# A change to a kernel

A Trainium2 kernel in raw Bass for eight cores. Each change is traced through the code before it is run; then its result is given, and at the end why.

## The inputs

From the reference program:

~~~python
kernel_name = 'mk_sandwich_d1_jaxref_1024_ee0b01'
def setup_inputs(seed: int = 0):
    np.random.seed(seed)
    _w = jnp.asarray
    def _L0_attn_setup():
        import jax, jax.numpy as jnp
        import numpy as np
        DIM = 1024
        def _circ_conv(x, key):
            D = x.shape[-1]
            return jnp.fft.irfft(jnp.fft.rfft(x, axis=-1) * jnp.fft.rfft(key), n=D, axis=-1)
        def _circ_corr(x, key):
            D = x.shape[-1]
            return jnp.fft.irfft(jnp.fft.rfft(x, axis=-1) * jnp.conj(jnp.fft.rfft(key)), n=D, axis=-1)
        key = jax.random.key(seed)
        k0, k1, k2 = jax.random.split(key, 3)
        B, T, D = (4, 2048, DIM)
        x = jax.random.normal(k0, (B, T, D), dtype=jnp.float32)
        bind_key = jax.random.normal(k1, (D,), dtype=jnp.float32) * 0.02
        unbind_key = jax.random.normal(k2, (D,), dtype=jnp.float32) * 0.02
        gate = jnp.ones((1,), dtype=jnp.float32)
        decay = jnp.asarray(0.9, dtype=jnp.float32)
        return {'x': x, 'bind_key': bind_key, 'unbind_key': unbind_key, 'gate': gate, 'decay': decay}
    _L0_attn_in = _L0_attn_setup()
    def _L0_ffn_setup():
        import jax, jax.numpy as jnp
        import numpy as np
        DIM = 1024
        HIDDEN = 3072
        SCALE = 1.0 / 127.0
        def _dequant(w_int, dtype):
            return w_int.astype(dtype) * jnp.asarray(SCALE, dtype)
        key = jax.random.key(seed)
        k_x, k_g, k_u, k_d = jax.random.split(key, 4)
        x = jax.random.normal(k_x, (4, 2048, DIM), dtype=jnp.float32)
        w_gate = jax.random.randint(k_g, (HIDDEN, DIM), -127, 128, dtype=jnp.int32)
        w_up = jax.random.randint(k_u, (HIDDEN, DIM), -127, 128, dtype=jnp.int32)
        w_down = jax.random.randint(k_d, (DIM, HIDDEN), -127, 128, dtype=jnp.int32)
        return {'x': x, 'w_gate': w_gate, 'w_up': w_up, 'w_down': w_down}
    _L0_ffn_in = _L0_ffn_setup()
    _d = {
        "L0_attn_x": _L0_attn_in["x"],
        "L0_attn_bind_key": _L0_attn_in["bind_key"],
        "L0_attn_unbind_key": _L0_attn_in["unbind_key"],
        "L0_attn_gate": _L0_attn_in["gate"],
        "L0_attn_decay": _L0_attn_in["decay"],
        "L0_ffn_w_gate": _L0_ffn_in["w_gate"],
        "L0_ffn_w_up": _L0_ffn_in["w_up"],
        "L0_ffn_w_down": _L0_ffn_in["w_down"],
    }
    _x0 = _d["L0_attn_x"]
    _d["L0_attn_x"] = jax.random.normal(jax.random.fold_in(jax.random.key(seed), 1), (8, 2048, 1024), dtype=_x0.dtype)
    del _x0
    return _d
~~~

## The kernel

This version passes the check below. Parts that the changes do not touch are left out, as marked.

~~~python
import itertools
import numpy as np
from contextlib import ExitStack
import concourse.bass as bass
import concourse.mybir as mybir
from concourse.bass_utils import run_bass_kernel_spmd
F32 = mybir.dt.float32
F16 = mybir.dt.float16
BF16 = mybir.dt.bfloat16
I32 = mybir.dt.int32
AF = mybir.ActivationFunctionType
ALU = mybir.AluOpType
TN = 16
ND = 8
NH = 24
NSLOT = 4
EPS = 1e-5
INV_D = 1.0 / 1024.0
INV127 = 1.0 / 127.0
UPS = INV127 * INV127
SLOTS = [(e, c) for c in range(2) for e in range(NSLOT)] + [(e, c) for e in range(NSLOT, 16) for c in range(2)]
UP_END = {e: max(n for n, (f, c) in enumerate(SLOTS) if f == e) for e in range(16)}
SCAN = {16 + 24 * (ch - 2) + d: (ch, d) for ch in (2, 3) for d in range(ND)}
RETR = {25 + 24 * (t // 4 - 2) + 4 * (t % 4) - (t == 15): t for t in range(8, 16)}
X1 = {s + 2: t for s, t in RETR.items()}
LN2 = {s + 3: t for s, t in RETR.items()}
STAT = {16 + 2 * i: 12 + i for i in range(4)}
XHAT = {24 + 4 * i: 12 + i for i in range(4)}
FOLD = {26 + 4 * i: 12 + i for i in range(4)}
TSUM = {41 + 2 * i: i for i in range(4)}
X2 = {s + 4: t for s, t in RETR.items() if t < 14}
TURN = {s + 7: t for s, t in RETR.items() if t < 14}
X2T2 = {s + 8: t for s, t in RETR.items() if t < 13}
ORD_OUT = [tuple(t for j in range(4) for t in (8 * hf + 4 + j, 8 * hf + j)) for hf in range(2)]
class Sig:
    def __init__(self, sem, step, at, counting):
        self.sem, self.step, self.at, self.n, self.counting = sem, step, at, 0, counting
    def up(self, *item):
        self.n += self.step
        self.at[item] = self.n
        return self.sem, self.step
    def __getitem__(self, item):
        item = item if isinstance(item, tuple) else (item,)
        return self.sem, self.at.get(item, self.step) if self.counting else self.at[item]
def build_nc():
    at = {}
    program(at, True)
    return program(at, False)
def wslot(e):
    return e % 4 if e < 12 else e % 3
def wprev(e):
    return max((f for f in range(e) if wslot(f) == wslot(e)), default=None)
def program(at, counting):
    nc = bass.Bass("TRN2", target_bir_lowering=False)
    xin = nc.dram_tensor("xin", [TN, 128, 1024], F32, kind="ExternalInput")
    hki = nc.dram_tensor("hki", [128, 789], F32, kind="ExternalInput")
    csti = nc.dram_tensor("csti", [128, 256], F16, kind="ExternalInput")
    csei = nc.dram_tensor("csei", [128, 384], F16, kind="ExternalInput")
    cspi = nc.dram_tensor("cspi", [128, 512], F16, kind="ExternalInput")
    idni = nc.dram_tensor("idni", [128, 128], F16, kind="ExternalInput")
    scai = nc.dram_tensor("scai", [128, 2], F32, kind="ExternalInput")
    wgu = nc.dram_tensor("wgu", [NH, 128, 2048], I32, kind="ExternalInput")
    wdt = nc.dram_tensor("wdt", [128, NH * 1024], I32, kind="ExternalInput")
    xsp = nc.dram_tensor("xsp", [TN, 128, 1024], F32)
    out = nc.dram_tensor("out", [TN, 128, 1024], F32, kind="ExternalOutput")
    es = ExitStack()
    def sig(name, step=1):
        return Sig(es.enter_context(nc.semaphore("s_" + name)), step, at.setdefault(name, {}), counting)
    def dsig(name):
        return sig(name, 16)
    top = [16512]
    def sbuf(name, cols, dt, nbytes, off=None):
        if off is None:
            off = top[0]
            top[0] += (nbytes + 31) // 32 * 32
        return nc.alloc_sbuf_tensor_at(name, [128, cols], dt, offset=off), off
    X, XOFF = [], []
# ... lines 78 to 83 left out
    HOFF = [h0 + 2048 * e for e in range(NH)]
    WD, WDOFF = sbuf("wd", NH * 1024, F16, NH * 2048)
    WGU, WOFF = [], []
# ... lines 87 to 90 left out
    V, VOFF = [], []
# ... lines 92 to 96 left out
    SIL = [sbuf(f"sil{i}", 512, F16, 1024)[0] for i in range(2)]
    G, GOFF = sbuf("g", 1408, BF16, 2816)
    PW, _ = sbuf("pw", 512, F32, 2048)
    L, _ = sbuf("l", 512, F16, 1024)
    IDN, _ = sbuf("idn", 128, F16, 256)
    STA, _ = sbuf("sta", 12 * 8, F32, 48 * 8)
    MV, _ = sbuf("mv", 2 * TN, F32, 8 * TN)
# ... lines 104 to 106 left out
    Z, NHF, ONCE, HG = col("z", 1), col("nhf", 1), col("once", 1), col("hg", 1)
# ... lines 108 to 110 left out
    MA, TA, MB, TB, GF = col("ma"), col("ta"), col("mb"), col("tb"), col("gf")
    assert top[0] <= 229368, top[0]
    LF, _ = sbuf("lf", 512, F32, 2048, HOFF[0])
    CST, _ = sbuf("cst", 256, F16, 512, HOFF[1])
    CSE, _ = sbuf("cse", 384, F16, 768, HOFF[1] + 512)
    HKF, _ = sbuf("hkf", 789, F32, 3156, HOFF[2])
    WARM, _ = sbuf("warm", 512, BF16, 1024, HOFF[5])
    HK, _ = sbuf("hk", 789, BF16, 1578, HOFF[8])
    CSP, _ = sbuf("csp", 512, F16, 1024, HOFF[9])
    WGU.append(sbuf("wgu3", 2048, F16, 4096, HOFF[12])[0])
    XH = [[sbuf(f"xh{c}_{i}", 1024, F16, 2048, HOFF[b + i])[0] for i in range(4)] for c, b in enumerate((20, 12, 20, 20))]
    ZT = [sbuf(f"zt{c}", 4096, BF16, 8192, HOFF[b])[0] for c, b in enumerate((16, 8, 16, 16))]
    XT = [sbuf(f"xt{i}", 1024, F16, 2048, HOFF[14 + i])[0] for i in range(2)]
    G32, _ = sbuf("g32", 1024, F32, 4096, WDOFF + 5 * 8192)
    GP, _ = sbuf("gp", 896, BF16, 1792, WDOFF + 5 * 8192 + 4096)
    GM, _ = sbuf("gm", 896, BF16, 1792, WDOFF + 5 * 8192 + 4096 + 1792)
    G2, _ = sbuf("g2", 1024, F32, 4096, WDOFF + 4 * 8192)
    JNK = [sbuf(f"jnk{i}", 1024, BF16, 2048, HOFF[6 + i])[0] for i in range(2)]
# ... lines 129 to 132 left out
    WP = [[sbuf(f"wp{i}{j}", 2048, F16, 4096, o)[0] for j, o in enumerate(oo)]
          for i, oo in enumerate(((XOFF[0], XOFF[1]), (XOFF[2], XOFF[3]), (XOFF[7], HOFF[22])))]
    WPH, _ = sbuf("wph", 8192, F16, 16384, HOFF[16])
    WS = [[sbuf(f"ws{i}{j}", 1536, F16, 3072, XOFF[4] + 6144 * i + 3072 * j)[0] for j in range(2)] for i in range(2)]
    HALL1, _ = sbuf("hall1", 22 * 1024, F16, 22 * 2048, HOFF[0])
    HTOP, _ = sbuf("htop", 2 * 1024, F16, 2 * 2048, XOFF[2])
    WA = [[sbuf(f"wa{k}{j}", 2048, F16, 4096, o)[0] for j, o in enumerate(oo)]
          for k, oo in ((8, (WDOFF + 4 * 8192, WDOFF + 4 * 8192 + 4096)), (9, (HOFF[20], WOFF[1])),
                        (10, (XOFF[7], HOFF[22])), (11, (WOFF[2], WOFF[0])))]
    TA_ = [sbuf(f"ta{i}", 2048, F16, 4096, XOFF[i])[0] for i in range(4)]
    TS = (dict(zip((5, 6, 7, 4), ((TA_[0], 512, 0), (TA_[1], 512, 0), (TA_[2], 512, 0), (TA_[3], 512, 0)))),
# ... lines 144 to 146 left out
    SILP = SIL + [sbuf(f"silp{i}", 512, F16, 1024, VOFF[1] + 2048 + 1024 * i)[0] for i in range(2)]
# ... lines 148 to 151 left out
    SH = [[sbuf(f"sh{i}{j}", 1536, F16, 3072, o)[0] for j, o in enumerate(oo)]
          for i, oo in enumerate(((XOFF[7], XOFF[6] + 1024, WOFF[2]), (XOFF[0], XOFF[0] + 3072, XOFF[3]),
                                  (XOFF[4], XOFF[4] + 3072, XOFF[4] + 6144)))]
    XR = [None] * TN
    for t, o in zip(ORD_OUT[0][0:4] + ORD_OUT[1], XOFF[0:4] + XOFF[8:12] + WOFF + [XOFF[7]]):
        XR[t] = sbuf(f"xr{t}", 1024, F32, 4096, o)[0]
    HR = [sbuf(f"hr{i}", 4096, F32, 16384, HOFF[8 * i])[0] for i in range(3)]
    HRP = {6: (0, 0), 2: (1, 256), 7: (1, 0), 3: (2, 256)}
    ps = lambda n, cols, dt: es.enter_context(nc.psum_tensor(n, [128, cols], dt))
    PA, PB, PC = ps("pa", 1024, F32), ps("pb", 1024, F32), ps("pc", 1024, F32)
    PS = ps("psc", 512, F32)
    PT = ps("pt", 1024, F16)
    SR = [PA[:, 0:512], PA[:, 512:1024], PS[:], PC[:, 0:512], PC[:, 512:1024]]
    RP = [PB, PC]
# ... lines 166 to 175 left out
    gate_done, up_done, block_done, down_done, prod_done = (sig(n) for n in ("gate", "up", "block", "down", "prod"))
    v_const, bn_done, stat_done, zt_v, s8_done, v_half = (sig(n) for n in ("vconst", "bn", "stat", "ztv", "s8", "vhalf"))
    v_done, x1_done, x2t_v, folded, fold_strip = (sig(n) for n in ("v", "x1", "x2tv", "fold", "gfold"))
    h_done, token_sum, part_done, fin_done = (sig(n) for n in ("h", "tsum", "part", "fin"))
# ... lines 180 to 184 left out
    def zt0(d):
        return zt_v[0, d] if d in (0, 3, 4) else zt_a[0, d]
    def wcol(hf, k, j, col, n):
        if (hf, k) == (1, 2):
            o = 1024 * (4 * j + col // 512) + col % 512
            return WPH[:, o:o + n]
        return (WP[k % 3] if hf else WA[k - 8])[j][:, col:col + n]
    PAIRS = ((8, 9, 10, 11), tuple(range(12)))
    PAIR_BANKS, pair_free, DB, db_free = [{}, {}], {}, [], {}
    ring = ["pc", "pc1", "ps", "pa0", "pa1", "pb0", "pb1"]
    last = {"pc": v_done[15, 1], "pc1": v_done[15, 1], "ps": zt_v[3, 5], "pa0": silu_done[30], "pa1": h_done[30],
            "pb0": silu_done[31], "pb1": h_done[31]}
    for hf in range(2):
# ... lines 198 to 213 left out
    BK = {"pa0": PA[:, 0:512], "pa1": PA[:, 512:1024], "pb0": PB[:, 0:512], "pb1": PB[:, 512:1024],
          "pc": PC[:, 0:512], "pc1": PC[:, 512:1024], "ps": PS[:]}
    GU = ((PA, "pa0", "pa1"), (PB, "pb0", "pb1"))
# ... lines 217 to 219 left out
    def x2_buf(t):
        return X2S2[t % 2] if t >= 8 else X2S1 if t % 2 else X2S
    def hcol(hf, f, col, n):
        ten, f = (HTOP, f - 22) if hf and f >= 22 else ((HALL, HALL1)[hf], f)
        return ten[:, 1024 * f + col:1024 * f + col + n]
    def x2n(c, d, i=None):
        if i is None:
            return X2N[:].rearrange("p (i c d t) -> p i c d t", c=2, d=ND, t=128)[:, :, c, d, :]
        o = 2048 * i + 1024 * c + 128 * d
        return X2N[:, o:o + 512].rearrange("p (d t) -> p d t", d=4)
    def tw(p, q):
        if p in (1, 2, 3, 7):
            row, c = {1: (0, 0), 2: (1, 0), 3: (1, 512), 7: (0, 512)}[p]
            return WD[:].rearrange("p (k r c) -> p k r c", r=2, c=1024)[:, 4 * q:4 * q + 4, row, c:c + 512]
        ten, o = (TW1, 2048 * q) if p == 5 else (TW2[q], 0) if p == 6 else (TW4, 2048 * q)
        return ten[:, o:o + 2048].rearrange("p (k c) -> p k c", c=512)
    def xr(t, lo=0, hi=1024):
        if t in HRP:
            i, o = HRP[t]
            return HR[i][:].rearrange("p (b c) -> p b c", c=512)[:, :, o:o + 128]
        return XR[t][:, lo:hi]
    def dram3(t, ap):
        return ap[t, :, :].rearrange("p (b c) -> p b c", c=128) if t in HRP else ap[t, :, :]
    def tensor_program(e):
        free = {}
        def scan_group(ch, d, bank, wait):
            if wait:
                e.wait_ge(*wait)
            for sg in range(4):
                i = e.matmul(bank[:, 128 * sg:512], XH[ch][sg][:, 128 * d:128 * d + 128], L[:, 0:512 - 128 * sg],
                             start=(sg == 0), stop=(sg == 3), skip_group_check=True)
            i.then_inc(*scanned.up(ch, d))
        def key_products(fc):
            if fc == 0:
                e.wait_ge(*v_const["hk"])
            for a in range(ND):
                i = e.matmul(PC[:, 512 * fc:512 * fc + 512], HK[:, 135 * fc + a:135 * fc + a + 128],
                             HK[:, 270 + a:270 + a + 512], start=(a == 0), stop=(a == ND - 1))
            i.then_inc(*key_done.up(fc))
        def scan_first():
            e.wait_ge(*v_const["l"])
            e.wait_ge(*xh_a[0])
            e.wait_ge(*xh_p[0])
            for d in range(ND):
                i = e.matmul(PA[:, 128 * d:128 * d + 128], XH[0][0][:, 128 * d:128 * d + 128], L[:, 0:128],
                             start=True, stop=True)
            i.then_inc(*zf_done.up())
        def scan_next(d, wait, first=False):
            if wait:
                e.wait_ge(*wait)
            if first:
                e.wait_ge(*a_const["l2"])
            for sg in range(4):
                if first and sg:
                    for w in ((xh_p[1],), (xh_a[2],), (xh_a[3], xh_p[3]))[sg - 1]:
                        e.wait_ge(*w)
                lo, off = (0, 128) if sg == 0 else (128 * sg - 128, 0)
                i = e.matmul(SR[d % 5][:, lo:384], XH[0][sg][:, 128 * d:128 * d + 128], L[:, off:off + 384 - lo],
                             start=(sg == 0), stop=(sg == 3), skip_group_check=True)
            i.then_inc(*scanned.up(0, d))
        def retrieve(t, fc, wait=None):
            pair = RP[t % 2]
            ch, j = t // 4, t % 4
            if wait:
                e.wait_ge(*wait)
            for a in range(ND):
                if fc == 0 and t == 0 and a in (0, 4):
                    e.wait_ge(*(zt_v["first"] if a == 0 else zt_a["first"]))
                if fc == 0 and t == 1:
                    e.wait_ge(*zt0(a))
                if fc == 0 and t == 5 and a in (0, 3, 5):
                    e.wait_ge(*zt_v[1, a])
                off = (512 * fc - 128 * a) % 1024
                i = e.matmul(pair[:, 512 * fc:512 * fc + 512], ZT[ch][:, 512 * a + 128 * j:512 * a + 128 * j + 128],
                             G[:, off:off + 512], start=(a == 0), stop=(a == ND - 1))
            i.then_inc(*retrieved.up(t, fc))
        def retrieve_folded(t):
            ch, j = t // 4, t % 4
            e.wait_ge(*(v_done[t - 1, 1] if t % 4 else zt_v[ch, 7]))
            if t == 8:
                e.wait_ge(*fold_strip["gp"])
                e.wait_ge(*fold_strip["gm"])
            for a in range(ND):
                g, off, lo = (GP, 384 - 128 * a, 0) if a < 4 else (GM, 896 - 128 * a, 512)
                i = e.matmul(PC[:, lo:lo + 512], ZT[ch][:, 512 * a + 128 * j:512 * a + 128 * j + 128],
                             g[:, off:off + 512], start=(a % 4 == 0), stop=(a % 4 == 3))
            i.then_inc(*retrieved.up(t, 1))
        def turn(t, *waits):
            e.wait_ge(*x2_done[t])
            for w in waits:
                e.wait_ge(*w)
            for d in range(ND):
                i = e.transpose(PT[:, 128 * d:128 * d + 128], x2_buf(t)[:, 128 * d:128 * d + 128], IDN[:])
            i.then_inc(*turned.up(t))
        def gate_up(n, half):
            f, c = SLOTS[n]
            ten, k0, k1 = GU[n % 2]
            if half == 0 and (c == 0 or n >= 8):
                e.wait_ge(*w_in[wslot(f)][f])
            if n == 0 and half == 0:
                e.wait_ge(*x2t_a[0])
                e.wait_ge(*x2t_v[3])
            if n == 4 and half == 0:
                e.wait_ge(*x2t_v[6])
                e.wait_ge(*x2t_a[7])
            if n >= 2:
                e.wait_ge(*(h_done[n - 2] if half else silu_done[n - 2]))
            else:
                e.wait_ge(*((zt_v[1, 6] if half == 0 else zt_v[1, 7]) if n == 0 else v_done[6]))
            for d in range(ND):
                i = e.matmul(ten[:, 512 * half:512 * half + 512], WGU[wslot(f)][:, 1024 * half + 128 * d:1024 * half + 128 * d + 128],
                             X2T[:, 1024 * d + 512 * c:1024 * d + 512 * c + 512], start=(d == 0), stop=(d == ND - 1))
            i.then_inc(*(up_done if half else gate_done).up(n))
        e.wait_ge(*v_const["warm"])
        for _ in range(28):
            e.matmul(PB[:, 0:512], WARM[:, 0:128], WARM[:], start=True, stop=True)
        key_products(0)
        scan_first()
        key_products(1)
        e.wait_ge(*v_const["gr"])
        e.wait_ge(*a_const["g", 1])
        retrieve(0, 0)
        retrieve(0, 1)
        scan_next(0, zt_v["first"], first=True)
        scan_next(2, None)
        scan_next(1, zt_a["first"])
        scan_next(5, zt0(0))
        scan_next(7, zt0(2))
        scan_next(3, v_const["g32"])
        scan_next(4, None)
        scan_next(6, zt0(1))
        retrieve(1, 0, zt0(4))
        retrieve(1, 1)
        retrieve(2, 0, v_done[0])
        retrieve(2, 1)
        for w in (xh_a[4], xh_p[5], xh_a[6], xh_a[7]):
            e.wait_ge(*w)
        scan_group(1, 2, SR[2], zt0(7))
        scan_group(1, 0, SR[0], zt0(5))
        scan_group(1, 1, SR[1], zt0(6))
        retrieve(3, 0, v_done[1])
        retrieve(3, 1)
        scan_group(1, 5, SR[2], zt_v[1, 2])
        scan_group(1, 3, SR[0], zt_v[1, 0])
        scan_group(1, 4, SR[1], zt_v[1, 1])
        turn(0, idn_in[0])
        scan_group(1, 6, SR[0], zt_v[1, 3])
        scan_group(1, 7, SR[1], zt_v[1, 4])
        retrieve(5, 0, v_done[3])
        retrieve(5, 1)
# ... lines 370 to 389 left out
        SB = (PC[:, 0:512], PC[:, 512:1024], PS)
        for s in range(16, 64):
            gate_up(s // 2, s % 2)
            if s in SCAN:
                ch, d = SCAN[s]
                if d == 0:
# ... lines 396 to 398 left out
                    else:
                        for w in (v_done[11, 1], folded[15]):
                            e.wait_ge(*w)
                scan_group(ch, d, SB[d % 3], zt_v[ch, d - 3] if d >= 3 else zt_v[1, 5] if ch == 2 else zt_v[2, 5])
            if s in RETR:
                retrieve_folded(RETR[s])
            if s in TURN:
                turn(TURN[s], x2t_a[TURN[s] - 1])
        def block(hf, k, m, p, key, first, last):
            S = WS[k % 2][m]
            raw = {1: (0, 0), 2: (0, 512), 4: (1, 512), 7: (1, 0)}.get(p)
            col = {5: 0, 6: 512, 3: 1024}.get(p)
            def moving(d):
                if hf and p in (1, 2, 3, 5):
                    r, c = {1: (0, 0), 2: (1, 0), 3: (1, 1), 5: (0, 1)}[p]
                    return x2n(c, 4 * r + d)
                ten, step, at = {1: (X2T, 1024, 0), 2: (X2T, 1024, 4096), 3: (X2T, 1024, 4608)}.get(p) or TS[hf][p]
                return ten[:, step * d + at:step * d + at + 512]
            for d in range(4):
                w = S[:, col + 128 * d:col + 128 * d + 128] if raw is None else wcol(hf, k, raw[0], 1024 * m + raw[1] + 128 * d, 128)
                i = e.matmul(BK[key], w, moving(d), start=(first and d == 0), stop=(last and d == 3), skip_group_check=True)
            i.then_inc(*block_done.up(hf, k, m, p))
        def pair(hf, k):
# ... lines 422 to 460 left out
        def product(hf, j, p, key, first, last, lo=0, hi=512, ks=range(NH // 2)):
            for k in ks:
                if p in (5, 6, 3):
                    w = SH[hf * (1 + j % 2)][(5, 6, 3).index(p)][:, 128 * k:128 * k + 128]
                else:
                    row, c = {1: (0, 0), 2: (1, 0), 4: (1, 512), 7: (0, 512)}[p]
                    w = hcol(hf, 2 * k + row, c + 128 * j, 128)
                if j < 2 and p == 1 and k == NH // 2 - 1:
                    e.wait_ge(*part_done[hf, 11, "h", 0])
                if hf == 0 and j == 0 and p in (1, 2) and k % 2 == 0:
                    e.wait_ge(*wd_in[k // 2][0])
                i = e.matmul(BK[key][:, 0:256] if lo else BK[key][:, 0:hi], w, tw(p, k // 4)[:, k % 4, lo:hi],
                             start=(first and k == 0), stop=(last and k == NH // 2 - 1), skip_group_check=True)
            if ks[-1] == NH // 2 - 1:
                i.then_inc(*prod_done.up(hf, j, p, lo))
        def p1(hf, j, ks=range(12)):
            if j == 0:
                e.wait_ge(*part_done[hf, 10, "h", 2])
            e.wait_ge(*db_free[hf, j, "a"])
            product(hf, j, 1, DB[hf][j]["a"], True, False, ks=ks)
        def p2(hf, j, ks=range(12)):
            if j == 0:
                e.wait_ge(*part_done[hf, 11, "h", 3])
            e.wait_ge(*down_copy[hf, j, "p1"])
            product(hf, j, 2, DB[hf][j]["a"], False, True, ks=ks)
        def p5(hf, j):
            if (hf, j) == (0, 0):
                e.wait_ge(*down_sum[5, 2])
            e.wait_ge(*h_sum[hf, j, 1, 1])
            e.wait_ge(*db_free[hf, j, "c"])
            product(hf, j, 5, DB[hf][j]["c"], True, False)
        def p6(hf, j):
            if (hf, j) == (0, 0):
                e.wait_ge(*down_sum[6, 2])
            e.wait_ge(*h_sum[hf, j, 1, 2])
            e.wait_ge(*down_copy[hf, j, "p1"])
            product(hf, j, 6, DB[hf][j]["b"], False, False)
        def p7(hf, j):
            if (hf, j) == (0, 0):
                e.wait_ge(*down_sum[7, 2])
            e.wait_ge(*h_sum[hf, j, 1, 3])
            e.wait_ge(*down_copy[hf, j, "u2"])
            product(hf, j, 7, DB[hf][j]["b"], False, False)
        def p4(hf, j):
            if (hf, j) == (0, 0):
                e.wait_ge(*down_sum[4, 2])
            e.wait_ge(*down_copy[hf, j, "u3"])
            product(hf, j, 4, DB[hf][j]["b"], False, True)
        def p3(hf, j):
            e.wait_ge(*h_sum[hf, j, 1, 4])
            e.wait_ge(*c_done[hf, j, "c", 1 if (hf, j) == (1, 3) else 0])
            if (hf, j) == (1, 3):
                product(hf, j, 3, DB[hf][j]["c"], False, True, 0, 256)
                product(hf, j, 3, DB[hf][j]["d"], False, True, 256, 512)
            else:
                product(hf, j, 3, DB[hf][j]["c"], False, True)
        def down(hf):
            half = range(6), range(6, 12)
            p1(hf, 0); p1(hf, 1); p2(hf, 0); p5(hf, 0); p6(hf, 0); p2(hf, 1, half[0]); p7(hf, 0); p2(hf, 1, half[1]); p4(hf, 0); p3(hf, 0)
            p5(hf, 1); p6(hf, 1); p1(hf, 2); p7(hf, 1); p2(hf, 2); p4(hf, 1); p3(hf, 1)
            p5(hf, 2); p6(hf, 2); p1(hf, 3, half[0]); p7(hf, 2); p1(hf, 3, half[1]); p4(hf, 2); p3(hf, 2)
            p5(hf, 3); p6(hf, 3); p2(hf, 3, half[0]); p7(hf, 3); p2(hf, 3, half[1]); p4(hf, 3); p3(hf, 3)
        free.update(pc=v_done[15, 1], pc1=v_done[15, 1], ps=zt_v[3, 5],
                    pa0=silu_done[30], pa1=h_done[30], pb0=silu_done[31], pb1=h_done[31])
        for k in PAIRS[0]:
# ... lines 526 to 533 left out
    def vector_program(e):
        def stats(t):
            e.wait_ge(*x_in[t][0])
            s = STA[:, 12 * (t % 8):12 * (t % 8) + 12]
            e.bn_stats(s[:, 0:6], X[t][:, 0:512])
            e.bn_stats(s[:, 6:12], X[t][:, 512:1024]).then_inc(*bn_done.up(t))
            e.wait_ge(*bn_done[t])
            e.bn_aggr(MV[:, 2 * t:2 * t + 2], s).then_inc(*stat_done.up(t))
        def next_out(d):
            e.wait_ge(*scanned[0, d])
            e.tensor_copy(ZT[0][:, 512 * d + 128:512 * d + 512], SR[d % 5][:, 0:384]).then_inc(*zt_v.up(0, d))
        def v_add(t):
            e.wait_ge(*retrieved[t, 1])
            e.wait_ge(*rows["nb1", t])
            if t >= 2:
                e.wait_ge(*x1_done[t - 2])
            e.scalar_tensor_tensor(V[t % 2][:], X[t][:], R1[:, t:t + 1], RP[t % 2][:], ALU.mult, ALU.add,
                                   accum_out=SV[:, t:t + 1]).then_inc(*v_done.up(t))
        def x1_add(t):
            e.wait_ge(*rows["r2", t])
            e.scalar_tensor_tensor(X[t][:], V[t % 2][:], R2[:, t:t + 1], X[t][:], ALU.mult, ALU.add,
                                   accum_out=SX[:, t:t + 1]).then_inc(*x1_done.up(t))
        def scan_out(ch, d, bank):
            e.wait_ge(*scanned[ch, d])
            e.scalar_tensor_tensor(ZT[ch][:, 512 * d:512 * d + 512], PW[:], S8[:, d:d + 1], bank[:],
                                   ALU.mult, ALU.add).then_inc(*zt_v.up(ch, d))
        def last_token(ch):
            e.tensor_copy(S8[:].rearrange("p (d o) -> p d o", o=1),
                          ZT[ch][:].rearrange("p (d t) -> p d t", d=ND)[:, :, 511:512]).then_inc(*s8_done.up(ch))
        def x2t_out(t):
            e.wait_ge(*turned[t])
            e.tensor_copy(x2t3[:, :, 128 * t:128 * t + 128], pt3).then_inc(*x2t_v.up(t))
        def fold(t):
            e.wait_ge(*(xh_a if t == 9 else xh_p)[t])
            dst, src = XH[t // 4][t % 4], XT[t % 2]
            e.tensor_tensor(dst[:, 0:512], src[:, 0:512], src[:, 512:1024], ALU.add)
            e.tensor_tensor(dst[:, 512:1024], src[:, 0:512], src[:, 512:1024], ALU.subtract).then_inc(*folded.up(t))
        def h_out(n):
            f, c = SLOTS[n]
            e.wait_ge(*silu_done[n])
            e.wait_ge(*up_done[n])
            e.scalar_tensor_tensor(hcol(0, f, 512 * c, 512), SIL[n % 2][:], UPS, GU[n % 2][0][:, 512:1024],
                                   ALU.mult, ALU.mult).then_inc(*h_done.up(n))
        def strip_fold():
            e.wait_ge(*v_const["g32"])
            e.tensor_tensor(G2[:, 0:512], G32[:, 0:512], G32[:, 512:1024], ALU.add).then_inc(*fold_strip.up("sum"))
            e.tensor_tensor(G2[:, 512:1024], G32[:, 0:512], G32[:, 512:1024], ALU.subtract).then_inc(*fold_strip.up("diff"))
            e.wait_ge(*a_const["gp"])
            e.tensor_copy(GP[:, 0:384], GP[:, 512:896]).then_inc(*fold_strip.up("gp"))
            e.wait_ge(*a_const["gm"])
            e.tensor_scalar(GM[:, 0:384], GM[:, 512:896], -1.0, None, ALU.mult).then_inc(*fold_strip.up("gm"))
        def v_folded(t):
            v, r1 = V[t % 2], R1[:, t:t + 1]
            e.wait_ge(*x1_done[t - 2])
            e.wait_ge(*retrieved[t, 1])
            e.wait_ge(*rows["nb1", t])
            for i, lo in enumerate((0, 512)):
                e.scalar_tensor_tensor(v[:, lo:lo + 512], X[t][:, lo:lo + 512], r1, PC[:, 0:512],
                                       ALU.mult, ALU.add).then_inc(*v_half.up(t, i))
            for i, (lo, s, acc) in enumerate(((0, 1.0, SV), (512, -1.0, SW))):
                e.wait_ge(*v_half[t, i])
                e.scalar_tensor_tensor(v[:, lo:lo + 512], PC[:, 512:1024], s, v[:, lo:lo + 512], ALU.mult, ALU.add,
                                       accum_out=acc[:, t:t + 1]).then_inc(*v_done.up(t, i))
        def token_sums(hf, i, last=False):
            def blk(r, c):
                return x2n(c, 4 * r, i) if hf else x2t3[:, 4 * r:4 * r + 4, 512 * c + 128 * i:512 * c + 128 * i + 128]
            def tv(p):
                if hf == 1 and p == 5:
                    return blk(0, 1)
                return TS[hf][p][0][:].rearrange("p (d t) -> p d t", d=4)[:, :, 128 * i:128 * i + 128]
            if last:
                e.tensor_tensor(tv(4), blk(1, 0), tv(6), ALU.subtract).then_inc(*token_sum.up(hf, i, 4))
                return
            e.tensor_tensor(tv(7), blk(1, 1), blk(0, 1), ALU.subtract).then_inc(*token_sum.up(hf, i, 1))
            e.wait_ge(*token_sum[hf, i, 1])
            e.tensor_tensor(tv(5), blk(0, 1), blk(0, 0), ALU.subtract).then_inc(*token_sum.up(hf, i, 2))
            e.wait_ge(*token_sum[hf, i, 2])
            e.tensor_tensor(tv(6), blk(1, 1), tv(5), ALU.subtract).then_inc(*token_sum.up(hf, i, 3))
            e.wait_ge(*token_sum[hf, i, 3])
            if hf == 0:
                e.tensor_tensor(tv(4), blk(1, 0), tv(6), ALU.subtract).then_inc(*token_sum.up(hf, i, 4))
        e.memset(WARM[:], 0.0).then_inc(*v_const.up("warm"))
        e.memset(Z[:], 0.0).then_inc(*v_const.up("z"))
        stats(0)
        e.wait_ge(*hk_in[0])
        e.tensor_copy(HK[:], HKF[:]).then_inc(*v_const.up("hk"))
        e.wait_ge(*a_const["lf"])
        e.tensor_tensor(L[:, 0:128], LF[:, 0:128], CST[:, 128:256], ALU.mult).then_inc(*v_const.up("l"))
        stats(1)
        e.wait_ge(*zf_done[()])
        e.tensor_copy(zt3[:, 0:4, 0:128], PA[:].rearrange("p (d t) -> p d t", d=ND)[:, 0:4, :]).then_inc(*zt_v.up("first"))
        e.wait_ge(*a_const["g", 0])
        e.tensor_copy(G[:, 1024:1408], G[:, 0:384]).then_inc(*v_const.up("gr"))
        stats(2)
        stats(3)
        e.wait_ge(*a_const["g", 1])
        e.tensor_copy(G32[:], PC[:]).then_inc(*v_const.up("g32"))
        stats(4)
        stats(5)
        next_out(0)
        stats(7)
        next_out(3)
        next_out(4)
        stats(6)
        e.wait_ge(*zt_a[0, 7])
        e.wait_ge(*zt_v[0, 4])
        last_token(0)
        v_add(0)
        stats(8)
        v_add(1)
        x1_add(0)
        v_add(2)
        x1_add(1)
        e.wait_ge(*a_const["pw"])
        e.wait_ge(*s8_done[0])
        scan_out(1, 1, SR[1]); scan_out(1, 2, SR[2]); scan_out(1, 0, SR[0])
        v_add(3)
        scan_out(1, 4, SR[1]); scan_out(1, 3, SR[0])
        x1_add(2)
        scan_out(1, 6, SR[0]); scan_out(1, 7, SR[1]); scan_out(1, 5, SR[2])
        e.wait_ge(*zt_v[1, 5])
        last_token(1)
        e.wait_ge(*s8_done[1])
        e.tensor_tensor(S8B[:, 0:4], S8[:, 0:4], S8[:, 4:8], ALU.add).then_inc(*s8_done.up("sum"))
        e.tensor_tensor(S8B[:, 4:8], S8[:, 0:4], S8[:, 4:8], ALU.subtract).then_inc(*s8_done.up("diff"))
        e.wait_ge(*s8_done["diff"])
        e.tensor_copy(S8[:], S8B[:]).then_inc(*s8_done.up("folded"))
        x1_add(3)
        x2t_out(1)
        v_add(5)
        stats(10)
        v_add(4)
        x1_add(5)
        x2t_out(2)
        x1_add(4)
        x2t_out(3)
        v_add(6)
        v_add(7)
        stats(11)
        stats(9)
        x1_add(6)
        x1_add(7)
        x2t_out(4)
        h_out(0)
        x2t_out(5)
        x2t_out(6)
        h_out(1); h_out(2); h_out(3)
        strip_fold()
        h_out(4)
        fold(11)
        h_out(5)
        fold(8)
        h_out(6)
        fold(9)
        h_out(7)
        fold(10)
        SB = (PC[:, 0:512], PC[:, 512:1024], PS)
        for s in range(16, 64):
            if s % 2:
                h_out(s // 2)
            if s in SCAN:
                ch, d = SCAN[s]
                if d == 0:
                    e.wait_ge(*s8_done["folded" if ch == 2 else 2])
                scan_out(ch, d, SB[d % 3])
                if (ch, d) == (2, 7):
                    e.wait_ge(*zt_v[2, 7])
                    last_token(2)
            if s in X1:
                x1_add(X1[s])
            if s in RETR:
                v_folded(RETR[s])
            if s in STAT:
                stats(STAT[s])
            if s in FOLD:
                fold(FOLD[s])
            if s in TSUM:
                if s == 41:
                    for t in range(4):
                        e.wait_ge(*spilled[t][0])
                token_sums(0, TSUM[s])
        def part(hf, k, name, m, dst, bank, src):
            e.tensor_tensor(dst, BK[bank], src[:], ALU.add).then_inc(*part_done.up(hf, k, name, m))
        def h_part(hf, k, i, r, c, src):
            e.wait_ge(*silu_part[hf, k, i])
            e.scalar_tensor_tensor(hcol(hf, 2 * k + r, 512 * c, 512), SILP[i][:], UPS, src,
                                   ALU.mult, ALU.mult).then_inc(*part_done.up(hf, k, "h", i))
        def pair(hf, k):
            (a0, b0, c0), (a1, b1, c1) = PAIR_BANKS[hf][k]
            e.wait_ge(*block_done[hf, k, 1, 2])
            if hf == 1 and k == 0:
                e.wait_ge(*prod_done[0, 3, 4, 0])
                e.wait_ge(*stored[6][0])
            if hf == 1 and k == 4:
                e.wait_ge(*stored[2][0])
                e.wait_ge(*stored[7][0])
            if hf == 1 and k == 8:
                e.wait_ge(*stored[3][0])
            h_part(hf, k, 0, 0, 0, BK[a1])
# ... lines 733 to 746 left out
        def add_back(t, cols=((0, 1024),)):
            for i, (lo, hi) in enumerate(cols):
                e.wait_ge(*y_done[t, i if len(cols) > 1 else 1])
                if i == 0:
                    e.wait_ge(*rows["gf", t])
                    e.wait_ge(*x_back[t][0])
                v = V[t % 8 < 4][:, lo:hi]
                if t in HRP:
                    v = v.rearrange("p (b c) -> p b c", c=128)
                e.scalar_tensor_tensor(xr(t, lo, hi), v, GF[:, t:t + 1], xr(t, lo, hi),
                                       ALU.subtract, ALU.add).then_inc(*fin_done.up(t, i))
# ... lines 758 to 813 left out
        def row_stats(hf, j, t, i, n, src):
            s = STA[:, 12 * j + (48 if t % 8 >= 4 else 0):][:, 0:6 * n]
            e.bn_stats(s[:, 6 * i:6 * i + 6], src).then_inc(*bn_done.up("y", t, i))
            if i == n - 1:
                e.wait_ge(*bn_done["y", t, i])
                e.bn_aggr(MV[:, 2 * t:2 * t + 2], s).then_inc(*stat_done.up("y", t))
        def tile_pair(hf, j):
# ... lines 821 to 857 left out
            if more:
                h_sums(hf, j + 1, 0, (4,))
                h_sums(hf, j + 1, 1, (4,))
            if hf == 0 and j < 2:
                for i in (2 * j, 2 * j + 1):
                    token_sums(1, i)
# ... lines 864 to 894 left out
    def scalar_program(e):
        def xhat(t, lo=0, hi=1024):
            e.wait_ge(*rows["nb1", t])
            dst = XH[t // 4][t % 4] if t < 8 else XT[t % 2]
            e.activation(dst[:, lo:hi], X[t][:, lo:hi], AF.Identity, bias=NB1[:, t:t + 1],
                         scale=R1[:, t:t + 1]).then_inc(*xh_a.up(t))
        def gate_strip(fc):
            e.wait_ge(*key_done[fc])
            e.activation(G[:, 512 * fc:512 * fc + 512], PC[:, 512 * fc:512 * fc + 512], AF.Identity, bias=0.0,
                         scale=SCA[:, 1:2]).then_inc(*a_const.up("g", fc))
        def next_out(d):
            e.wait_ge(*scanned[0, d])
            e.activation(ZT[0][:, 512 * d + 128:512 * d + 512], SR[d % 5][:, 0:384], AF.Identity, bias=0.0,
                         scale=1.0).then_inc(*zt_a.up(0, d))
        def square(t):
            e.wait_ge(*(v_done[t] if t < 8 else v_done[t, 1]))
            j = next(turns) if t < 8 else 2
            if junk_last[j]:
                e.wait_ge(*junk_last[j])
            e.activation(JNK[j][:], V[t % 2][:], AF.Square, bias=NB1[:, t:t + 1], scale=1.0,
                         accum_out=SQV[:, t:t + 1]).then_inc(*sq_done.up(t))
            junk_last[j] = sq_done[t]
        def square_x(t):
            e.wait_ge(*x1_done[t])
            j = next(turns) if t < 8 else 2
            if junk_last[j]:
                e.wait_ge(*junk_last[j])
            e.activation(JNK[j][:], X[t][:], AF.Square, bias=MV[:, 2 * t:2 * t + 1], scale=-1.0,
                         accum_out=SQX[:, t:t + 1]).then_inc(*sqx_done.up(t))
            junk_last[j] = sqx_done[t]
        turns = itertools.cycle((0, 1))
        junk_last = [None, None, None]
        def x2_scale(t, *waits):
            e.wait_ge(*rows["nb3", t])
            for w in waits:
                e.wait_ge(*w)
            e.activation(x2_buf(t)[:], X[t][:], AF.Identity, bias=NB3[:, t:t + 1],
                         scale=R3[:, t:t + 1]).then_inc(*x2_done.up(t))
        def x2t_out(t):
            e.wait_ge(*turned[t])
            if t < 8:
                dst = x2t3[:, :, 128 * t:128 * t + 128]
            else:
                o = 2048 * (t % 4) + 1024 * (t // 4 - 2)
                dst = X2N[:, o:o + 1024].rearrange("p (d t) -> p d t", d=ND)
                e.wait_ge(*spilled[8 + t % 4][0])
            e.activation(dst, pt3, AF.Identity, bias=0.0, scale=1.0).then_inc(*x2t_a.up(t))
        def silu(n):
            e.wait_ge(*gate_done[n])
            if n >= 2:
                e.wait_ge(*h_done[n - 2])
            e.activation(SIL[n % 2][:], GU[n % 2][0][:, 0:512], AF.Silu, bias=Z[:],
                         scale=INV127).then_inc(*silu_done.up(n))
# ... lines 948 to 969 left out
        e.activation(PW[:], CSP[:], AF.Exp, bias=0.0, scale=LND[:]).then_inc(*a_const.up("pw"))
        next_out(2)
        next_out(1)
        xhat(4)
        next_out(5)
        next_out(6)
        next_out(7)
        xhat(7)
        square(0)
# ... lines 979 to 1021 left out
        for s in range(16, 64):
            if s % 2 == 0:
                silu(s // 2)
            if s in LN2 and s < 63:
                square_x(LN2[s])
            if s in X2:
# ... lines 1028 to 1036 left out
        def pair(hf, k):
            (a0, b0, c0), (a1, b1, c1) = PAIR_BANKS[hf][k]
            first = k == PAIRS[hf][0]
            def copy(name, m, dst, bank):
                e.activation(dst, BK[bank], AF.Identity, bias=0.0, scale=1.0).then_inc(*pair_copy.up(hf, k, name, m))
            def seed(m, a, b):
                e.wait_ge(*block_done[hf, k, m, 1])
                e.wait_ge(*pair_free[hf, k, b])
                copy("p1", m, BK[b], a)
            def silu_of(i, src):
                if not first:
                    e.wait_ge(*part_done[hf, k - 1, "h", i])
                elif hf == 0 and i < 2:
                    e.wait_ge(*h_done[30 + i])
                elif hf == 1:
                    e.wait_ge(*(part_done[0, 11, "h", i] if i < 2 else fin_done[3, 0]))
                e.activation(SILP[i][:], src, AF.Silu, bias=Z[:], scale=INV127).then_inc(*silu_part.up(hf, k, i))
            seed(0, a0, b0)
            if first and hf:
                scale_row(0, 3, 7)
            elif first:
                square_x(15)
            seed(1, a1, b1)
            if first and hf:
                scale_row(0, 3, 3)
            for m, b in ((0, b0), (1, b1)):
# ... lines 1063 to 1067 left out
                else:
                    e.wait_ge(*(c_done[0, 3, "c", 0] if hf else zt_v[3, 5]))
                copy("u2", m, U2[m][:], b)
            e.wait_ge(*block_done[hf, k, 0, 2])
            silu_of(0, BK[a0])
            for m, b in ((0, b0), (1, b1)):
# ... lines 1074 to 1080 left out
                copy("u3", m, U3[m][:], b)
            if hf == 0 and k < 11:
                x2t_out(5 + k)
            e.wait_ge(*part_done[hf, k, "c22", 0])
            silu_of(1, U3[0][:])
            e.wait_ge(*block_done[hf, k, 0, 4])
            silu_of(3, BK[b0])
            if hf == 0 and k < 10:
                x2_scale(6 + k, turned[4 + k])
            e.wait_ge(*part_done[hf, k, "c12", 0])
            silu_of(2, U2[0][:])
        def copy(name, hf, j, dst, src):
            e.activation(dst, src, AF.Identity, bias=0.0, scale=1.0).then_inc(*down_copy.up(hf, j, name))
        def seed_down(hf, j):
            e.wait_ge(*prod_done[hf, j, 1, 0])
            e.wait_ge(*db_free[hf, j, "b"])
            copy("p1", hf, j, BK[DB[hf][j]["b"]], BK[DB[hf][j]["a"]])
        def keep_u2(hf, j):
            e.wait_ge(*prod_done[hf, j, 6, 0])
            e.wait_ge(*(c_done[hf, j - 1, "c", 0] if j else silu_part[hf, 11, 2]))
            copy("u2", hf, j, U2[0][:], BK[DB[hf][j]["b"]])
        def keep_u3(hf, j):
            e.wait_ge(*prod_done[hf, j, 7, 0])
            e.wait_ge(*(y_done[8 * hf + 3 + j, 1] if j else silu_part[hf, 11, 1]))
            copy("u3", hf, j, U3[0][:], BK[DB[hf][j]["b"]])
        def scale_row(hf, j, t):
            a, b, c = (BK[DB[hf][j][n]] for n in "abc")
            e.wait_ge(*rows["r1y", t])
            e.wait_ge(*(fin_done[t - 1, 0] if j else part_done[hf, 11, "h", 2]))
            pieces = [(0, 512, b), (512, 1024, U3[0][:])] if t % 8 >= 4 else [(0, 512, a), (512, 1024, c)]
            if t == 11:
                pieces[1:] = [(512, 768, c[:, 0:256]), (768, 1024, BK[DB[hf][j]["d"]][:, 0:256])]
            for i, (lo, hi, src) in enumerate(pieces):
                e.activation(V[t % 8 < 4][:, lo:hi], src, AF.Identity, bias=0.0, scale=R1[:, t:t + 1]).then_inc(*y_done.up(t, i))
        def down(hf):
            ta, tb = 8 * hf, 8 * hf + 4
            seed_down(hf, 0); seed_down(hf, 1)
            keep_u2(hf, 0); keep_u3(hf, 0); scale_row(hf, 0, tb)
            keep_u2(hf, 1); scale_row(hf, 0, ta); seed_down(hf, 2); keep_u3(hf, 1); scale_row(hf, 1, tb + 1)
            keep_u2(hf, 2); scale_row(hf, 1, ta + 1); keep_u3(hf, 2); seed_down(hf, 3); scale_row(hf, 2, tb + 2)
            keep_u2(hf, 3); scale_row(hf, 2, ta + 2); keep_u3(hf, 3)
            if hf:
                scale_row(hf, 3, tb + 3); scale_row(hf, 3, ta + 3)
# ... lines 1124 to 1131 left out
    def gpsimd_program(e):
        def row(name, t, dst, src, s1, s2, op0, op1):
            e.tensor_scalar(dst[:, t:t + 1], src, s1, s2, op0, op1).then_inc(*rows.up(name, t))
        def power(name, t, dst):
            e.wait_ge(*rows[name + "a", t])
            e.tensor_tensor(dst[:, t:t + 1], dst[:, t:t + 1], NHF[:], ALU.pow).then_inc(*rows.up(name, t))
        def ln1_rows(t):
            e.wait_ge(*stat_done[t])
            row("r1a", t, R1, MV[:, 2 * t + 1:2 * t + 2], EPS, 1.0, ALU.add, ALU.mult)
            power("r1", t, R1)
            e.wait_ge(*rows["r1", t])
            row("nb1", t, NB1, MV[:, 2 * t:2 * t + 1], R1[:, t:t + 1], -1.0, ALU.mult, ALU.mult)
        def xhat(t, lo=0, hi=1024):
            e.wait_ge(*rows["nb1", t])
            dst = XH[t // 4][t % 4] if t < 8 else XT[t % 2]
            e.tensor_scalar(dst[:, lo:hi], X[t][:, lo:hi], R1[:, t:t + 1], NB1[:, t:t + 1], ALU.mult,
                            ALU.add).then_inc(*xh_p.up(t))
        def v_sum(t):
            e.wait_ge(*v_done[t, 1])
            e.tensor_tensor(SV[:, t:t + 1], SV[:, t:t + 1], SW[:, t:t + 1], ALU.add).then_inc(*rows.up("sv", t))
            e.wait_ge(*rows["sv", t])
        def lna_first(t):
            if t < 8:
                e.wait_ge(*v_done[t])
            row("ma", t, MA, SV[:, t:t + 1], INV_D, NB1[:, t:t + 1], ALU.mult, ALU.add)
            e.wait_ge(*rows["ma", t])
            row("ta", t, TA, MA[:, t:t + 1], MA[:, t:t + 1], EPS, ALU.mult, ALU.subtract)
        def lna_last(t):
            e.wait_ge(*sq_done[t])
            e.wait_ge(*rows["ta", t])
            row("r2a", t, R2, SQV[:, t:t + 1], INV_D, TA[:, t:t + 1], ALU.mult, ALU.subtract)
            power("r2", t, R2)
        def ln2_first(t):
            e.wait_ge(*x1_done[t])
            row("mb", t, MB, SX[:, t:t + 1], INV_D, MV[:, 2 * t:2 * t + 1], ALU.mult, ALU.subtract)
            e.wait_ge(*rows["mb", t])
            row("tb", t, TB, MB[:, t:t + 1], MB[:, t:t + 1], EPS, ALU.mult, ALU.subtract)
        def ln2_last(t):
            e.wait_ge(*sqx_done[t])
            e.wait_ge(*rows["tb", t])
            row("r3a", t, R3, SQX[:, t:t + 1], INV_D, TB[:, t:t + 1], ALU.mult, ALU.subtract)
            power("r3", t, R3)
            e.wait_ge(*rows["r3", t])
            row("nb3", t, NB3, SX[:, t:t + 1], -INV_D, R3[:, t:t + 1], ALU.mult, ALU.mult)
        def c2_row(t):
            row("nc2", t, NC2, SV[:, t:t + 1], INV_D, R2[:, t:t + 1], ALU.mult, ALU.mult)
        def load_w(f, *waits):
            if wprev(f) is not None:
                e.wait_ge(*up_done[UP_END[wprev(f)]])
            for w in waits:
                e.wait_ge(*w)
            e.dma_start(out=WGU[wslot(f)][:], in_=wgu[f, :, :]).then_inc(*w_in[wslot(f)].up(f))
        def load_wd(i):
            e.dma_start(out=WD[:, 4096 * i:4096 * i + 4096], in_=wdt[:, 4096 * i:4096 * i + 4096]).then_inc(*wd_in[i].up(0))
        def load_pair(hf, k, j, *waits):
            for w in waits:
                e.wait_ge(*w)
            if hf and k >= 3 and j == 0:
                e.wait_ge(*block_done[1, k - 3, 1, 3])
            if (hf, k) == (1, 2):
                dst = WPH[:].rearrange("p (b c) -> p b c", c=1024)[:, 4 * j:4 * j + 4, 0:512]
                src = wgu[2 * k + j, :, :].rearrange("p (b c) -> p b c", c=512)
            else:
                dst, src = (WP[k % 3] if hf else WA[k - 8])[j][:], wgu[2 * k + j, :, :]
            e.dma_start(out=dst, in_=src).then_inc(*wp_in[hf, k % 3, j].up(hf, k))
        def weight_sums(hf, k, m, *waits):
            S = WS[k % 2][m]
# ... lines 1199 to 1267 left out
        for s in range(16, 64):
            f, c = SLOTS[s // 2]
            if s % 2 and c:
                for g in range(8, 16):
                    if wprev(g) == f:
# ... lines 1273 to 1314 left out
        def down(t):
            e.wait_ge(*stat_done["y", t])
            row("r1ya", t, R1, MV[:, 2 * t + 1:2 * t + 2], EPS, 1.0, ALU.add, ALU.mult)
            power("r1y", t, R1)
            e.wait_ge(*rows["r1y", t])
            row("gf", t, GF, MV[:, 2 * t:2 * t + 1], R1[:, t:t + 1], NC2[:, t:t + 1], ALU.mult, ALU.add)
# ... lines 1321 to 1361 left out
        def back(t):
            e.wait_ge(*spilled[t][0])
            e.dma_start(out=xr(t), in_=dram3(t, xsp)).then_inc(*x_back[t].up(0))
        def store(t):
            for j, (lo, hi) in enumerate(((0, 512), (512, 768)) if t == 11 else ((0, 1024),)):
                e.wait_ge(*fin_done[t, j])
                dst = out[t, :, lo:hi] if t == 11 else dram3(t, out)
                e.dma_start(out=dst, in_=xr(t, lo, hi)).then_inc(*stored[t].up(j))
# ... lines 1370 to 1389 left out
        def _(e):
            sync_program(e)
        @block.gpsimd
        def _(e):
            gpsimd_program(e)
        @block.vector
        def _(e):
            vector_program(e)
        @block.scalar
        def _(e):
            scalar_program(e)
        @block.tensor
        def _(e):
            tensor_program(e)
# ... lines 1404 to 1441 left out
~~~

## The check

Each version is built for the chip and then run in the instruction-level simulator with its race detector on. The run must end, and the outputs must be finite and agree with the reference within bounds. A version can fail by a data race, a semaphore race, a deadlock, NaN or inf, wrong values, a read of memory that it has not written, or a refusal by the build. The simulator fills memory that was never written with NaN and refuses most reads of bytes that still belong to an earlier tile. The race detector takes semaphore waits and drains, with what follows from them, as order. Queue order serves between TensorE's matmuls and transposes, except in the row-tile case below; on another engine it does not order a compute instruction's write after an earlier compute instruction's read, whatever the distance. It also counts as data races, when nothing orders them, two engines on one PSUM bank and 32-partition quadrant, reads included; two matmuls from different row tiles of one tiling mode into one bank and quadrant; and two Pool instructions in which different Q7 cores both read or both write the same 16 partitions, the cores being counted from each operand's start partition. A wait on an engine's compute instruction covers its earlier compute instructions. Most reads of SBUF or PSUM bytes last written under another tensor's name are refused, padding included.

## Change 1, to the kernel above

~~~diff
--- before.py
+++ after.py
@@ -629,8 +629,8 @@
         e.wait_ge(*a_const["g", 1])
         e.tensor_copy(G32[:], PC[:]).then_inc(*v_const.up("g32"))
         stats(4)
+        next_out(0)
         stats(5)
-        next_out(0)
         stats(7)
         next_out(3)
         next_out(4)
@@ -643,15 +643,15 @@
         v_add(1)
         x1_add(0)
         v_add(2)
-        x1_add(1)
         e.wait_ge(*a_const["pw"])
         e.wait_ge(*s8_done[0])
-        scan_out(1, 1, SR[1]); scan_out(1, 2, SR[2]); scan_out(1, 0, SR[0])
+        scan_out(1, 2, SR[2]); scan_out(1, 0, SR[0]); scan_out(1, 1, SR[1])
+        x1_add(1)
         v_add(3)
-        scan_out(1, 4, SR[1]); scan_out(1, 3, SR[0])
+        scan_out(1, 3, SR[0]); scan_out(1, 4, SR[1]); scan_out(1, 5, SR[2])
         x1_add(2)
-        scan_out(1, 6, SR[0]); scan_out(1, 7, SR[1]); scan_out(1, 5, SR[2])
-        e.wait_ge(*zt_v[1, 5])
+        scan_out(1, 6, SR[0]); scan_out(1, 7, SR[1])
+        e.wait_ge(*zt_v[1, 7])
         last_token(1)
         e.wait_ge(*s8_done[1])
         e.tensor_tensor(S8B[:, 0:4], S8[:, 0:4], S8[:, 4:8], ALU.add).then_inc(*s8_done.up("sum"))
~~~

### Trace

1. Hunks in order.
 - Hunk 1: in the vector queue `next_out(0)` moves ahead of `stats(5)`. It touches `SR[0]` (PA first bank), ZT[0] block 0, the `zt`/`bn`/`stat` counters, STA and MV.
 - Hunk 2a: `x1_add(1)` moves from before the `a_const["pw"]` wait to after three scan_outs.
 - Hunk 2b: chunk 1 scan_outs go from order 1,2,0,4,3,6,7,5 to 2,0,1,3,4,5,6,7. `scan_out(1, 5)` now precedes `x1_add(2)`, while 6 and 7 follow it.
 - Hunk 2c: the wait before `last_token(1)` becomes `zt_v[1, 7]`.

2. Hunk 1: can `next_out(0)` block the vector queue before `stats(5)` in a cycle? It waits on `scanned[0, 0]`, from `scan_next(0, zt_v["first"], first=True)`. That matmul group reads XH[0][0..3], so it needs rows of tiles 0 to 3, whose stats are issued earlier. `retrieve(0, ...)` before it needs "first", "gr" and the G strips, and `zt_v["first"]` and "gr" are issued earlier on this queue. Nothing printed there needs tile 5, so no cycle appears. `scan_next(5, zt0(0))` reuses SR[0] only after the copy out, which now happens sooner.

3. Hunk 2a: does delaying `x1_add(1)` break V buffering or close a cycle? `v_add(3)` rewrites V[1] and waits on `x1_done[1]`. The new order still has `x1_add(1)` before `v_add(3)`. The earlier scan_outs need `scanned[1, 2]`, `[1, 0]`, `[1, 1]`. Those groups follow `retrieve(2, ...)` in the tensor queue, which waits on `v_done[0]`, already issued. PW comes from the scalar queue before `square(0)`, which the earlier `x1_add(0)` already requires. This closes.

4. Bank reuse under the new counts. With base value b before chunk 1, `zt_v` is now: d2=b+1, d0=b+2, d1=b+3, d3=b+4, d4=b+5, d5=b+6, d6=b+7, d7=b+8. The tensor queue issues groups 2,0,1, then 5 (SR2 after d2), 3 (SR0 after d0), 4 (SR1 after d1), 6 (SR0 after d3), 7 (SR1 after d4). Each wait names the bank's previous reader. Issue order 5,3,4 against scan_out order 3,4,5 makes no cycle, since group 5 needs only d2. Later, `gate_up(0, ...)` waits on d6 and d7 for PA's two banks, their last readers, and group (2,0) waits on d5 for a PC bank. Those reuses hold.

5. `last_token(1)` reads column 511 of all eight blocks. `zt_v[1, 7]` is b+8, the last increment, so it covers every block.

6. Other readers of ZT[1]: `retrieve(5, 0, v_done[3])` carries `if fc == 0 and t == 5 and a in (0, 3, 5): e.wait_ge(*zt_v[1, a])`. Do these three waits cover all eight blocks? Under the old order 1,2,0,4,3,6,7,5, d0 implied d1 and d2, d3 implied d4, and d5, being last, implied d6 and d7.

7. Under the new order, a=0 waits for b+2, which covers d2 and d0. Block 1 is covered by `v_done[3]`, issued after `scan_out(1, 1)`, and by the wait of group (1,4). At a=3, b+4 covers d3. Block 4 is covered by group (1,7), which waited on `zt_v[1, 4]` earlier in the tensor queue.

8. At a=5 the wait is b+6, which covers d5 but not d6 or d7. At a=6 the matmul reads `ZT[1][:, 3200:3328]` (512·6 + 128·1), and at a=7 it reads 3712:3840, with no further wait. Their writers are `scan_out(1, 6)` and `scan_out(1, 7)`, values b+7 and b+8, issued after `x1_add(2)`. Could another wait supply the order? `turn(0)` waits on `x2_done[0]` and `idn_in`; group (1,6) on d3; group (1,7) on d4; `retrieve(5, ...)` on `v_done[3]`. All of these precede the two writes. The `scanned` increments order the matmul scans before the scan_outs, not the scan_outs before this retrieval.

9. Is the write at least early in practice? After d5 the vector engine runs the 1024-column `x1_add(2)`, gated by `rows["r2", 2]`, before `scan_out(1, 6)`. The tensor queue needs only the a=5 matmul before reading block 6. The read can therefore easily come first, on bytes not yet written under this name. The pair is unordered on every schedule: SBUF, a vector write against a tensor read. The Trainium skill (the architecture overview) states that engines run in parallel and synchronize only through semaphores.

10. Weighing: the unordered accesses to ZT[1] blocks 6 and 7 are certain. A stale or unwritten read is a consequence that depends on timing, so it ranks second. Hunk 1, the bank reuse and the `last_token(1)` wait all hold. The forecast is a data race between `retrieve(5, 0)` and `scan_out(1, 6)`/`(1, 7)`.

Verdict before the run: it fails with a data race (chance of passing: 4 in 100).

### Result

The version read memory that it had not written, or went out of bounds.

~~~text
RuntimeError: Attempt to read data for sbuf tensor zt1_126 (id: 89) accessed memory that's uninitialized
~~~

## Trying a fix

Steps 8 and 9 found it: the message's zt1 is ZT[1], whose blocks 6 and 7 `retrieve(5, 0)` reads after only `zt_v[1, 5]`. The repair must supply waits for `zt_v[1, 6]` and `zt_v[1, 7]` at that consumer, keeping the new order of scan_outs.

~~~diff
--- before.py
+++ after.py
@@ -288,5 +288,5 @@
                 if fc == 0 and t == 1:
                     e.wait_ge(*zt0(a))
-                if fc == 0 and t == 5 and a in (0, 3, 5):
+                if fc == 0 and t == 5 and a in (0, 3, 5, 6, 7):
                     e.wait_ge(*zt_v[1, a])
                 off = (512 * fc - 128 * a) % 1024
~~~

Each of blocks 5, 6 and 7 now has its own wait, and blocks 0 to 4 keep the cover named in step 7. Groups (1, 6) and (1, 7) come before this retrieval in the tensor queue, so their scan_outs can finish and no cycle is visible. No count or space changes. The remaining risk is a wait in a left-out line that still takes `zt_v[1, 5]` as the end of chunk 1. Chance of passing: 88 in 100.

The patched version passed the check.

The run confirms that waits at a=6 and a=7 suffice for the check; the version was not run on a chip. The patch cures the fault and keeps the change whole. "The repair must supply waits for `zt_v[1, 6]`" overstates: `zt_v[1, 7]` at a=6 would cover both blocks. The printed lines show no other reader of ZT[1] that lacks a wait; for the readers in left-out lines only the passing run speaks.

## Why change 1 failed

A wait for a count covers the writes up to that count and no later ones. Before the change the vector queue ended chunk 1 with `scan_out(1, 5, SR[2])`, so the a=5 wait of `retrieve(5, 0)` was a wait for the last of the eight increments and protected the two blocks behind it as well. After the change the same wait stops two increments short of the last.

The rule on unwritten memory is the checker's. A chip could be harmed too: the Trainium skill's architecture overview says that engines run in parallel and synchronize only through semaphores, so the matmul could use stale bytes for tile 5.

The trace in hindsight. The forecast named a data race where the run reported an unwritten read, though steps 6 to 9 reached the cause. Step 10 went wrong: "A stale or unwritten read is a consequence that depends on timing, so it ranks second." It put the race report ahead of the read. Step 9 already held the evidence against this: "After d5 the vector engine runs the 1024-column `x1_add(2)`", while "The tensor queue needs only the a=5 matmul before reading block 6." Block 6 has no earlier writer under its own tensor's name, and the check refuses a read of unwritten memory, so a run in which the read comes first can stop there. Weighing the two queues after d5 would have favoured the unwritten read.

Step 4 has a smaller slip. It says that group (2,0) waits on d5 "for a PC bank". In chunk 1, `scan_out(1, 5, SR[2])` reads `PS`, while group (2,0) writes `PC[:, 0:512]`; that wait therefore names a reader of another bank. The slip does not bear on the result, and the patched version passes with that wait unchanged.

To carry over. When copies into one buffer are reordered, check every reader that relies on the wait for one copy to cover others. If the reader arrives before the first write of those bytes in the run, and its read is one that the check refuses, expect the unwritten read to be reported rather than the race.
